# A change to a kernel

A Trainium2 kernel in raw Bass. Each change is traced through the code before it is run; then its result is given, and at the end why.

## The inputs

From the reference program:

~~~python
kernel_name = 'mk_sandwich_d1_jaxref_r8_fc14f4'
~~~

The reference program's inputs, by name, type and shape:

~~~text
L0_attn_hidden_states: float32 [2, 1024, 512]
L0_attn_w_in: float32 [1284, 512]
L0_attn_conv_w: float32 [768, 4]
L0_attn_conv_b: float32 [768]
L0_attn_A_log: float32 [4]
L0_attn_D: float32 [4]
L0_attn_dt_bias: float32 [4]
L0_attn_w_out: float32 [512, 512]
L0_attn_ln1_w: float32 [512]
L0_attn_ln2_w: float32 [512]
L0_attn_gate_w: float32 [1792, 512]
L0_attn_up_w: float32 [1792, 512]
L0_attn_down_w: float32 [512, 1792]
L0_ffn_W_res: float32 [16, 512]
L0_ffn_W_pre: float32 [4, 512]
L0_ffn_W_post: float32 [4, 512]
L0_ffn_H_res_base: float32 [4, 4]
L0_ffn_H_pre_base: float32 [4]
L0_ffn_H_post_base: float32 [4]
L0_ffn_gate: float32 [1]
L0_ffn_W_branch: float32 [128, 128]
~~~

## The kernel

This version passes the check below. Parts that the changes do not touch are left out, as marked.

~~~python
from contextlib import ExitStack
import concourse.bass as bass
from concourse import mybir
F32 = mybir.dt.float32
F32R = mybir.dt.float32r
ACT = mybir.ActivationFunctionType
ALU = mybir.AluOpType
AX = mybir.AxisListType
P = 128
D = 512
KD = D // P
H = 4
INTER = 1792
NJ = INTER // P
TOK = 2048
BATCHES = 2
TA = 256
CA = TA // P
NA = TOK // TA
TB = 512
CB = TB // P
NB = TOK // TB
# ... lines 23 to 26 left out
NLOG = 24
SINK = 50
# ... lines 29 to 31 left out
SHIFT = 80.0
SCALE_UP = 5.5406223843935098e34
# ... lines 34 to 40 stand in the diff
    names = " ".join("bcde"[:len(ap.shape) - 2])
    return ap[bass.ds(m, 1)].rearrange(f"a p {names} -> (a p) {names}") if len(ap.shape) == 3 else \
        ap[bass.ds(m, 1)].squeeze(0)
class Steps:
    def __init__(self, eng, sem, per_tile):
        self.eng, self.sem, self.per_tile, self.k, self.m = eng, sem, per_tile, 0, 0
    def begin(self, m):
        self.m, self.k = m, 0
    def done(self, ins):
        ins.then_inc(self.sem, 1)
        self.k += 1
    def wait(self, back=0):
        self.eng.wait_ge(self.sem, self.m * self.per_tile + (self.k - back))
    def end(self):
        assert self.k == self.per_tile, (self.k, self.per_tile)
def heads(ap):
    return ap.rearrange("p (h q) -> p h q", h=H)
def mamba_mlp_mhc(nc, x, w_in, w_dt, conv_w, conv_b, w_out, gate_w, up_w, down_w, ln_w,
# ... lines 59 to 64 left out
    out_b = out.rearrange("(m t p) d -> m p t d", t=CB, p=P)
    h_scr_b = h_scr.rearrange("(m u) p t d -> m u p t d", u=2)
    h2t_scr_b = h2t_scr.rearrange("(m u) p k q -> m u p k q", u=2)
    with ExitStack() as whole:
        def sem(name):
            return whole.enter_context(nc.semaphore(name))
        def sb(stack, name, shape, dt=F32):
            return stack.enter_context(nc.sbuf_tensor(name, shape, dt))
        ident = sb(whole, "ident", [P, P])
# ... lines 74 to 76 left out
        halfc = sb(whole, "halfc", [P, CB])
        idle = sb(whole, "idle", [P, 1])
        epsc = sb(whole, "epsc", [P, CB])
        epsm = sb(whole, "epsm", [P, CB])
        gate_hi = sb(whole, "gate_hi", [P, NJ, KD * P], F32R)
        gate_lo = sb(whole, "gate_lo", [P, NJ, KD * P], F32R)
        banks = [whole.enter_context(nc.psum_tensor(f"bank{i}", [P, 512], F32)) for i in range(8)]
        with ExitStack() as st:
# ... lines 85 to 203 left out
            with nc.Block() as block:
                @block.sync
                def _(sp):
# ... lines 207 to 214 left out
                    for n, (kind, a, c0, w) in enumerate(pieces):
                        if n >= 2:
                            sp.wait_ge(wlo, n - 1)
                        src = w_in[:, a, c0:c0 + w] if kind == "in" else gate_w[:, a, :]
                        sp.dma_start(w_raw[:, n % 2, 0:w], src).then_inc(wraw_in[n % 2], 16)
                    def load_x(m, q):
                        sp.wait_ge(u_ready, (m - 2) * CA + CA)
                        sp.dma_start(x_t[:, q, :, :], at_tile(x_a, m)).then_inc(x_in[q], 16)
                    def store(m):
                        sp.wait_ge(h2_ready, m * CA + CA)
                        sp.dma_start(at_tile(h_scr, m), h[:, :, :]).then_inc(a_out, 16)
                        sp.wait_ge(h2t_ready, m * 2 + 2)
                        sp.dma_start(at_tile(h2t_scr, m), h2t[:, :, :]).then_inc(a_out, 16)
# ... lines 228 to 334 left out
                def _(act):
# ... lines 336 to 396 left out
                    for n_, (kind, r, c0, w) in enumerate(pieces):
                        act.wait_ge(wraw_in[n_ % 2], 16 * (n_ // 2 + 1))
                        if kind == "in":
                            a.activation(win_hi[:, r, c0:c0 + w], w_raw[:, n_ % 2, 0:w], ACT.Copy,
                                         scale=ln_sb[:, r:r + 1]).then_inc(whi, 1)
                        else:
                            for k in range(KD):
                                ins = a.activation(gate_hi[:, r, k * P:k * P + P],
                                                   w_raw[:, n_ % 2, k * P:k * P + P], ACT.Copy,
                                                   scale=ln_sb[:, KD + k:KD + k + 1])
# ... lines 407 to 451 left out
                def _(dve):
# ... lines 453 to 493 left out
                    def conv(m, q, g):
# ... lines 495 to 499 left out
                        for tap in range(TAPS - 1, -1, -1):
                            for ch in (2 * g, 2 * g + 1):
                                src = xraw[:, ch, tap:tap + TA]
# ... lines 503 to 510 left out
                    def xbc_silu(m, q):
                        dve.wait_ge(xtanh, m + 1)
                        flat = xbc[:, q, :, :].rearrange("p c q -> p (c q)")
# ... lines 514 to 586 left out
                    def state_update(m, q, c):
                        dve.wait_ge(st_done, m * CA + c + 1)
                        dve.wait_ge(cd_ready, m * CA + c + 1)
                        last = q == 1 and c == CA - 1
                        for hh in range(H):
                            ins = v.scalar_tensor_tensor(state[:, hh * P:hh * P + P], state[:, hh * P:hh * P + P],
# ... lines 593 to 613 left out
                    for n_, (kind, r, c0, w) in enumerate(pieces):
# ... lines 615 to 620 left out
                        else:
                            for k in range(KD):
                                ins = v.scalar_tensor_tensor(gate_lo[:, r, k * P:k * P + P],
# ... lines 624 to 628 left out
                        if n_ == PIN - 1:
                            dve.wait_ge(su_a, 3)
                            for k in range(KD):
                                ins = v.scalar_tensor_tensor(wdt_lo[:, k, :], wdt_raw[:, k, :],
# ... lines 633 to 680 left out
                def _(pe):
                    t_ = nc.tensor
# ... lines 683 to 694 left out
                    def in_proj(m, q, g):
# ... lines 696 to 702 left out
                        bank = b_ip[(q + g) % 2]
# ... lines 704 to 802 left out
        with ExitStack() as st:
# ... lines 804 to 809 left out
            hm = sb(st, "hm", [P, CB, D])
            x1 = sb(st, "x1", [P, CB, D])
            xn = sb(st, "xn", [P, CB, D])
# ... lines 813 to 843 stand in the diff
            k_in = sem("b_constants_loaded")
            ur_in = [sem("up_raw_loaded_0"), sem("up_raw_loaded_1")]
# ... lines 846 to 850 left out
            xb_in = sem("x_again_loaded")
            hh_ready = sem("h2_hi_ready")
# ... lines 853 to 860 stand in the diff
            c_step = sem("mhc_vector_steps")
            mom_b = sem("mlp_output_moments_ready")
# ... lines 863 to 867 left out
            xn_ready = sem("streams_ready")
            xt_done = sem("streams_transposed")
            xt_ready = sem("streams_transpose_copied")
            lg_done = sem("logits_done")
            sm_in = sem("softmax_inputs_ready")
            sm_exp = sem("softmax_exps_ready")
            z_in = sem("sinkhorn_inputs_ready")
            z_exp = sem("sinkhorn_exps_ready")
            xp_ready = sem("x_pre_ready")
            xpt_done = sem("x_pre_transposed")
            xpt_ready = sem("x_pre_transpose_copied")
            br_done = sem("branch_product_done")
            mom_f = sem("mix_moments_ready")
# ... lines 881 to 887 stand in the diff
                    def load_h2(m):
                        if not (isinstance(m, int) and m == 0):
                            sp.wait_ge(hl_ready, m * KD)
                        for uu in range(2):
                            sp.dma_start(h2_raw[:, :, uu * TA:uu * TA + TA],
                                         at_tile(h2t_scr_b[:, uu], m)).then_inc(h2_in, 16)
                    def load_hm(m):
                        if not (isinstance(m, int) and m == 0):
                            sp.wait_ge(x1_ready, m * CB)
                        for uu in range(2):
                            sp.dma_start(hm[:, 2 * uu:2 * uu + 2, :], at_tile(h_scr_b[:, uu], m))\
                                .then_inc(hm_in, 16)
                    def load_x(m):
                        if not (isinstance(m, int) and m == 0):
                            sp.wait_ge(fin, m * CB)
                        sp.dma_start(x1[:, :, :], at_tile(x_b, m)).then_inc(xb_in, 16)
# ... lines 904 to 910 stand in the diff
                    for j in range(NJ):
                        if j >= 2:
                            sp.wait_ge(up_l, j - 1)
                        sp.dma_start(up_raw[:, j % 2, :], up_w[:, j, :]).then_inc(ur_in[j % 2], 16)
# ... lines 915 to 928 stand in the diff
                    def out_scale(m):
                        pool.wait_ge(mom_b, m * CB + CB)
                        g.tensor_tensor(bv[:, :], bm[:, :, 1], epsc[:, :], ALU.add).then_inc(lnb, 1)
                        pool.wait_ge(lnb, m * 2 + 1)
                        g.tensor_tensor(br[:, :], bv[:, :], halfc[:, :], ALU.pow).then_inc(lnb, 1)
                    def x1_add(m):
                        pool.wait_ge(xb_in, m * 16 + 16)
                        for t in range(CB):
                            pool.wait_ge(nb_ready, m * CB + t + 1)
                            g.tensor_tensor(x1[:, t, :], x1[:, t, :], hm[:, t, :], ALU.add).then_inc(x1_ready, 1)
                    def x1_scales(m):
# ... lines 940 to 943 left out
                        s.wait()
                        s.done(g.tensor_tensor(br[:, :], bv[:, :], halfc[:, :], ALU.pow))
                        s.wait()
                        s.done(g.tensor_tensor(bq[:, :], br[:, :], br[:, :], ALU.mult))
                        s.wait()
                        s.done(g.tensor_tensor(bq[:, :], bq[:, :], bm[:, :, 1], ALU.mult))
                        s.wait()
                        s.done(g.tensor_tensor(bq[:, :], bq[:, :], epsm[:, :], ALU.add))
# ... lines 952 to 976 stand in the diff
                def _(act):
                    a = nc.scalar
                    for j in range(NJ):
# ... lines 980 to 984 left out
                        if j == 0:
                            a.activation(sg[:, 0:1], rows_sb[:, 16:17], ACT.Exp, scale=-1.0).then_inc(b_su, 1)
# ... lines 987 to 989 left out
                    def h2_high(m):
                        act.wait_ge(h2_in, m * 32 + 32)
# ... lines 992 to 1002 stand in the diff
                        if not (isinstance(m, int) and i == 0):
                            act.wait_ge(lg_done, i)
                        a.copy(tr[:, :], b_tr[:, :]).then_inc(xt_ready, 1)
                    def softmax_exp(m):
# ... lines 1007 to 1015 stand in the diff
                        act.wait_ge(xpt_done, i + 1)
                        if t > 0:
                            act.wait_ge(br_done, i)
# ... lines 1019 to 1037 stand in the diff
                        body(m, True, True, m - 1)
                    body(0, False, True, NB - 1)
                @block.vector
                def _(dve):
                    v = nc.vector
                    PER = CSTEPS
                    for j in range(NJ):
                        dve.wait_ge(up_h, j + 1)
                        for k in range(KD):
                            ins = v.scalar_tensor_tensor(up_lo[:, j, k * P:k * P + P],
# ... lines 1048 to 1066 left out
                    after(v.tensor_scalar(sg[:, 3:4], sg[:, 2:3], -1.0, 1.0, ALU.mult, ALU.add))
                    after(v.memset(eye[:, :, :, :], 0.0))
                    for i in range(4):
                        after(v.tensor_scalar(eye[:, i, :, i], eye[:, i, :, i], sg[:, 3:4], None, ALU.add))
                    def h2_low(m):
                        for k in range(KD):
# ... lines 1073 to 1089 stand in the diff
                        dve.wait_ge(hm_in, m * 32 + 32)
                        for t in range(CB):
                            v.tensor_tensor(hm[:, t, :], b_down[t][:, :], hm[:, t, :], ALU.add)\
                                .then_inc(mo_ready, 1)
                    s = Steps(dve, c_step, PER)
                    def step(ins, wait=True):
                        s.done(ins)
                        if wait:
                            s.wait()
                    def norm_out(m):
                        for t in range(CB):
                            dve.wait_ge(mo_ready, m * CB + t + 1)
                            step(v.bn_stats(b6[:, t, :], hm[:, t, :]), wait=False)
                        s.wait()
                        v.memset(idle[:, :], 0.0)
                        for t in range(CB):
                            v.bn_aggr(bm[:, t, :], b6[:, t, :]).then_inc(mom_b, 1)
                        dve.wait_ge(lnb, m * 2 + 2)
                        for t in range(CB):
                            v.tensor_scalar(hm[:, t, :], hm[:, t, :], bm[:, t, 0:1], br[:, t:t + 1],
                                            ALU.subtract, ALU.mult).then_inc(nb_ready, 1)
# ... lines 1111 to 1122 left out
                    def logits(m):
                        dve.wait_ge(lnx, m * 6 + 6)
                        dve.wait_ge(lg_done, m * CB + CB)
                        for t in range(CB):
                            step(v.scalar_tensor_tensor(lg[:, t, :], b_lg[:, t * NLOG:(t + 1) * NLOG],
                                                        bx[:, t:t + 1], rows_sb[:, 17:17 + NLOG],
                                                        ALU.mult, ALU.add), wait=(t == CB - 1))
                        pp = lg[:, :, 16:24].rearrange("p t (s j) -> p t s j", s=2)
                        sm4 = sm[:, :, :].rearrange("p t (s j) -> p t s j", s=2)
                        mx = smx[:, :, :].rearrange("p t (s o) -> p t s o", o=1)
# ... lines 1133 to 1154 stand in the diff
                        dve.wait_ge(sm_exp, m + 1)
                        step(v.tensor_reduce(smx[:, :, :], sm4, AX.X, ALU.add))
                        step(v.reciprocal(smx[:, :, :], smx[:, :, :]))
# ... lines 1158 to 1222 stand in the diff
                            k = halves[0]
                            if k % 2 == 0:
                                sink_row()
# ... lines 1226 to 1276 stand in the diff
                                n += 1
# ... lines 1278 to 1288 stand in the diff
                            pe.wait_ge(up_l, j + 1)
                        if not (isinstance(m, int) and i == 0):
                            pe.wait_ge(glu_ready, i)
                        product(m, j, b_up, up_hi, up_lo, up_done)
                    def down(m, j):
                        i = m * NJ + j
                        pe.wait_ge(glu_ready, i + 1)
                        if j == 0:
                            if isinstance(m, int) and m == 0:
                                pe.wait_ge(k_in, 16 * (2 + NJ))
                            else:
                                pe.wait_ge(mo_ready, m * CB)
                        for t in range(CB):
# ... lines 1302 to 1342 stand in the diff
                    with pe.Fori(1, NB) as m:
                        body(m, True, True, m - 1, False)
                    body(0, False, True, NB - 1, False)
# ... lines 1346 to 1384 left out
~~~

## The check

Each version is built for the chip and then run in the instruction-level simulator with its race detector on. The run must end, and the outputs must be finite and agree with the reference within bounds. A version can fail by a data race, a semaphore race, a deadlock, NaN or inf, wrong values, a read of memory that it has not written, or a refusal by the build. The simulator fills memory that was never written with NaN and refuses most reads of bytes that still belong to an earlier tile. The race detector takes semaphore waits and drains, with what follows from them, as order. Queue order serves between TensorE's matmuls and transposes, except in the row-tile case below; on another engine it does not order a compute instruction's write after an earlier compute instruction's read, whatever the distance. It also counts as data races, when nothing orders them, two engines on one PSUM bank and 32-partition quadrant, reads included; two matmuls from different row tiles of one tiling mode into one bank and quadrant; and two Pool instructions in which different Q7 cores both read or both write the same 16 partitions, the cores being counted from each operand's start partition. A wait on an engine's compute instruction covers its earlier compute instructions. Most reads of SBUF or PSUM bytes last written under another tensor's name are refused, padding included.

## Change 1, to the kernel above

~~~diff
--- before.py
+++ after.py
@@ -34,7 +34,7 @@
 LN1P_TERMS = 8
 SU_G = 14
 SU_V = 4
-CSTEPS = 2 * CB + (2 * CB + 4) + 6 + 3 * (2 * SINK - 1) + 1 + CB * (3 + 16 + 4 + 1)
+CSTEPS = 2 * CB + (2 * CB + 7) + 3 + 6 + 6 * (2 * SINK - 1) + 3 * CB + 16 * (CB - 1) + CB
 def at_tile(ap, m):
     if isinstance(m, int):
         return ap[m]
@@ -813,31 +813,31 @@
             th = sb(st, "th", [P, TB])
             glu = sb(st, "glu", [P, 2, TB])
             tr = sb(st, "tr", [P, D])
-            mix = sb(st, "mix", [P, 2, D])
+            prod = tr
+            mix = sb(st, "mix", [P, CB, D])
             up_raw = mix
             wlog = sb(st, "wlog", [P, KD, NLOG])
             wbr = sb(st, "wbr", [P, P])
-            xpre = sb(st, "xpre", [P, P])
             sg = sb(st, "sg", [P, 4])
-            eye = sb(st, "eye", [P, 4, CB, 4])
+            eye = sb(st, "eye", [P, 4, 2, 4])
             b6 = sb(st, "b6", [P, CB, 6])
             bm = sb(st, "bm", [P, CB, 2])
             bv = sb(st, "bv", [P, CB])
             br = sb(st, "br", [P, CB])
             bq = sb(st, "bq", [P, CB])
             bx = sb(st, "bx", [P, CB])
-            f6 = sb(st, "f6", [P, 2, 6])
-            fm = sb(st, "fm", [P, 2, 2])
-            fv = sb(st, "fv", [P, 2])
-            fr = sb(st, "fr", [P, 2])
+            f6 = sb(st, "f6", [P, CB, 6])
+            fm = sb(st, "fm", [P, CB, 2])
+            fv = sb(st, "fv", [P, CB])
+            fr = sb(st, "fr", [P, CB])
             lg = sb(st, "lg", [P, CB, NLOG])
             sm = sb(st, "sm", [P, CB, 8])
             smx = sb(st, "smx", [P, CB, 2])
-            zl = sb(st, "zl", [P, 4, CB, 4])
-            ze = sb(st, "ze", [P, 4, CB, 4])
-            pm = sb(st, "pm", [P, 4, CB, 4])
-            rowv = sb(st, "rowv", [P, 4, CB])
-            colv = sb(st, "colv", [P, CB, 4])
+            zl = sb(st, "zl", [P, 2, 4, 2, 4])
+            ze = sb(st, "ze", [P, 2, 4, 2, 4])
+            pm = sb(st, "pm", [P, 2, 4, 2, 4])
+            rowv = sb(st, "rowv", [P, 2, 4, 2])
+            colv = sb(st, "colv", [P, 2, 2, 4])
             b_gate, b_up = banks[0], banks[1]
             b_down = banks[2:6]
             b_tr, b_lg = banks[6], banks[7]
@@ -853,8 +853,7 @@
             hl_ready = sem("h2_lo_ready")
             gate_done = sem("gate_product_done")
             up_done = sem("up_product_done")
-            th_ready = sem("gate_tanh_ready")
-            s1_ready = sem("gate_silu_ready")
+            th_ready = sem("gate_silu_ready")
             glu_ready = sem("glu_ready")
             down_done = sem("down_product_done")
             mo_ready = sem("mlp_output_ready")
@@ -881,7 +880,10 @@
             lnf = sem("mix_scale_ready")
             fin_n = sem("mix_normalized")
             fin = sem("tile_output_ready")
-            b_out = [sem("even_outputs_stored"), sem("odd_outputs_stored")]
+            hres_ready = sem("stream_mixers_ready")
+            ym_ready = sem("branch_share_ready")
+            pool_mix = sem("gpsimd_mixing_steps")
+            b_out = sem("outputs_stored")
             with nc.Block() as block:
                 @block.sync
                 def _(sp):
@@ -904,7 +906,7 @@
                     def store(m):
                         for t in range(CB):
                             sp.wait_ge(fin, m * CB + t + 1)
-                            sp.dma_start(at_tile(out_b[:, :, t], m), mix[:, t % 2, :]).then_inc(b_out[t % 2], 16)
+                            sp.dma_start(at_tile(out_b[:, :, t], m), mix[:, t, :]).then_inc(b_out, 16)
                     load_h2(0)
                     sp.dma_start(wlog[:, :, :], w_logit).then_inc(k_in, 16)
                     sp.dma_start(wbr[:, :], w_branch).then_inc(k_in, 16)
@@ -915,14 +917,17 @@
                         sp.dma_start(down_sb[:, j, :], down_w[:, j, :]).then_inc(k_in, 16)
                     load_hm(0)
                     load_x(0)
-                    with sp.Fori(1, NB) as m:
-                        load_h2(m)
+                    load_h2(1)
+                    with sp.Fori(1, NB - 1) as m:
                         load_hm(m)
+                        load_h2(m + 1)
                         store(m - 1)
                         load_x(m)
+                    load_hm(NB - 1)
+                    store(NB - 2)
+                    load_x(NB - 1)
                     store(NB - 1)
-                    for half in b_out:
-                        sp.wait_ge(half, 16 * TOK // P // 2)
+                    sp.wait_ge(b_out, 16 * TOK // P)
                 @block.gpsimd
                 def _(pool):
                     g = nc.gpsimd
@@ -952,25 +957,43 @@
                         s.wait()
                         s.done(g.tensor_tensor(bx[:, :], bq[:, :], halfc[:, :], ALU.pow))
                         s.end()
+                    def pool_mixing(m):
+                        t = CB - 1
+                        s = Steps(pool, pool_mix, 8)
+                        s.begin(m)
+                        pool.wait_ge(hres_ready, m * 2 + 2)
+                        pool.wait_ge(ym_ready, m * CB + CB)
+                        for jj in range(4):
+                            hcol = pm[:, t // 2, :, t % 2, jj:jj + 1].broadcast_to([P, 4, P])
+                            xj = xn[:, t, jj * P:jj * P + P].rearrange("p (o q) -> p o q", o=1).broadcast_to([P, 4, P])
+                            if jj > 0:
+                                s.wait()
+                            s.done(g.tensor_tensor(heads(prod[:, :]), xj, hcol, ALU.mult))
+                            s.wait()
+                            s.done(g.tensor_tensor(mix[:, t, :], mix[:, t, :], prod[:, :], ALU.add))
+                        s.end()
                     def mix_scale(m, t):
                         i = m * CB + t
                         pool.wait_ge(mom_f, i + 1)
-                        g.tensor_tensor(fv[:, t % 2:t % 2 + 1], fm[:, t % 2, 1:2], epsc[:, 0:1], ALU.add)\
+                        g.tensor_tensor(fv[:, t:t + 1], fm[:, t, 1:2], epsc[:, 0:1], ALU.add)\
                             .then_inc(lnf, 1)
                         pool.wait_ge(lnf, i * 2 + 1)
-                        g.tensor_tensor(fr[:, t % 2:t % 2 + 1], fv[:, t % 2:t % 2 + 1], halfc[:, 0:1], ALU.pow)\
+                        g.tensor_tensor(fr[:, t:t + 1], fv[:, t:t + 1], halfc[:, 0:1], ALU.pow)\
                             .then_inc(lnf, 1)
                     def final_add(m, t):
                         pool.wait_ge(fin_n, m * CB + t + 1)
-                        g.tensor_tensor(mix[:, t % 2, :], mix[:, t % 2, :], x1[:, t, :], ALU.add)\
+                        g.tensor_tensor(mix[:, t, :], mix[:, t, :], x1[:, t, :], ALU.add)\
                             .then_inc(fin, 1)
                     def mhc(m):
                         out_scale(m)
                         x1_add(m)
                         x1_scales(m)
+                        pool_mixing(m)
                         for t in range(CB):
                             mix_scale(m, t)
-                            final_add(m, t)
+                            if t > 0:
+                                final_add(m, t - 1)
+                        final_add(m, CB - 1)
                     with pool.Fori(0, NB) as m:
                         mhc(m)
                 @block.scalar
@@ -992,11 +1015,11 @@
                         act.wait_ge(up_done, m * NJ)
                         for k in range(KD):
                             a.copy(h2_hi[:, k, :], h2_raw[:, k, :]).then_inc(hh_ready, 1)
-                    def gate_tanh(m, j):
+                    def gate_silu(m, j):
                         act.wait_ge(gate_done, m * NJ + j + 1)
                         if not (isinstance(m, int) and m * NJ + j == 0):
                             act.wait_ge(glu_ready, m * NJ + j)
-                        a.activation(th[:, :], b_gate[:, :], ACT.Tanh, scale=0.5).then_inc(th_ready, 1)
+                        a.activation(th[:, :], b_gate[:, :], ACT.Silu).then_inc(th_ready, 1)
                     def tr_copy(m, t):
                         i = m * CB + t
                         act.wait_ge(xt_done, i + 1)
@@ -1007,9 +1030,9 @@
                         act.wait_ge(sm_in, m + 1)
                         a.activation(sm[:, :, :], sm[:, :, :], ACT.Exp).then_inc(sm_exp, 1)
                     def sink_exp(m):
-                        act.wait_ge(z_in, m + 1)
+                        act.wait_ge(z_in, m * 2 + 2)
                         a.activation(ze[:, :, :, :], zl[:, :, :, :], ACT.Exp).then_inc(z_exp, 1)
-                        act.wait_ge(z_in, m + 1)
+                        act.wait_ge(z_in, m * 2 + 2)
                         a.activation(pm[:, :, :, :], pm[:, :, :, :], ACT.Exp).then_inc(z_exp, 1)
                     def xpre_copy(m, t):
                         i = m * CB + t
@@ -1019,19 +1042,29 @@
                         else:
                             act.wait_ge(lg_done, i + CB)
                         a.copy(tr[:, 0:P], b_lg[:, 0:P]).then_inc(xpt_ready, 1)
+                    def branch_share(m, t):
+                        i = m * CB + t
+                        act.wait_ge(br_done, i + 1)
+                        for ii in range(4):
+                            ins = a.activation(mix[:, t, ii * P:ii * P + P], b_lg[:, P:2 * P], ACT.Copy,
+                                               scale=sm[:, t, 4 + ii:5 + ii])
+                        ins.then_inc(ym_ready, 1)
                     def body(m, mlp, mhc, c):
                         for j in range(NJ):
+                            if mhc and j == 2:
+                                tr_copy(c, 0)
                             if mlp:
-                                gate_tanh(m, j)
+                                gate_silu(m, j)
                             if mhc:
                                 if j == 2:
-                                    for t in range(CB):
+                                    for t in range(1, CB):
                                         tr_copy(c, t)
                                 if j == 3:
                                     softmax_exp(c)
                                     sink_exp(c)
-                                if j >= 10:
-                                    xpre_copy(c, j - 10)
+                                if 5 <= j < 5 + CB:
+                                    xpre_copy(c, j - 5)
+                                    branch_share(c, j - 5)
                     body(0, True, False, 0)
                     with act.Fori(1, NB) as m:
                         h2_high(m)
@@ -1073,17 +1106,13 @@
                             dve.wait_ge(hh_ready, m * KD + k + 1)
                             v.tensor_tensor(h2_lo[:, k, :], h2_raw[:, k, :], h2_hi[:, k, :].bitcast(F32),
                                             ALU.subtract).then_inc(hl_ready, 1)
-                    def gate_silu(m, j):
-                        dve.wait_ge(th_ready, m * NJ + j + 1)
-                        v.scalar_tensor_tensor(th[:, :], th[:, :], 1.0, b_gate[:, :], ALU.add, ALU.mult)\
-                            .then_inc(s1_ready, 1)
                     def gate_up(m, j):
                         i = m * NJ + j
+                        dve.wait_ge(th_ready, i + 1)
                         dve.wait_ge(up_done, i + 1)
-                        dve.wait_ge(s1_ready, i + 1)
                         if not (isinstance(m, int) and i < 2):
                             dve.wait_ge(down_done, i - 1)
-                        v.scalar_tensor_tensor(glu[:, j % 2, :], th[:, :], 0.5, b_up[:, :], ALU.mult, ALU.mult)\
+                        v.tensor_tensor(glu[:, j % 2, :], th[:, :], b_up[:, :], ALU.mult)\
                             .then_inc(glu_ready, 1)
                     def mlp_out(m):
                         dve.wait_ge(down_done, m * NJ + NJ)
@@ -1133,22 +1162,30 @@
                         step(v.tensor_reduce(smx[:, :, :], pp, AX.X, ALU.max))
                         v.tensor_tensor(sm4, pp, mx.broadcast_to([P, CB, 2, 4]), ALU.subtract).then_inc(sm_in, 1)
                         for t in range(CB):
-                            step(v.tensor_scalar(zl[:, :, t, :], lg[:, t, 0:16].rearrange("p (i j) -> p i j", i=4),
+                            step(v.tensor_scalar(zl[:, t // 2, :, t % 2, :],
+                                                 lg[:, t, 0:16].rearrange("p (i j) -> p i j", i=4),
                                                  10.0, None, ALU.mult), wait=(t == CB - 1))
-                        step(v.tensor_reduce(rowv[:, :, :], zl[:, :, :, :], AX.X, ALU.max))
-                        step(v.tensor_tensor(zl[:, :, :, :], zl[:, :, :, :],
-                                             rowv[:, :, :].rearrange("p i (t o) -> p i t o", o=1)
-                                             .broadcast_to([P, 4, CB, 4]), ALU.subtract))
-                        step(v.tensor_reduce(colv[:, :, :], zl[:, :, :, :].rearrange("p i t j -> p t j i"),
-                                             AX.X, ALU.max))
-                        cb = colv[:, :, :].rearrange("p (o t) j -> p o (t j)", o=1).broadcast_to([P, 4, 4 * CB])
-                        v.scalar_tensor_tensor(pm[:, :, :, :].rearrange("p i t j -> p i (t j)"),
-                                               zl[:, :, :, :].rearrange("p i t j -> p i (t j)"), SHIFT, cb,
-                                               ALU.add, ALU.subtract).then_inc(z_in, 1)
-                    pit = pm[:, :, :, :].rearrange("p i t j -> p (i t) j")
-                    pij = pm[:, :, :, :].rearrange("p i t j -> p i (t j)")
-                    row_b = rowv[:, :, :].rearrange("p i (t o) -> p (i t) o", o=1).broadcast_to([P, 4 * CB, 4])
-                    col_b = colv[:, :, :].rearrange("p (o t) j -> p o (t j)", o=1).broadcast_to([P, 4, 4 * CB])
+                        both(lambda c: v.tensor_reduce(rowv[:, c, :, :], zl[:, c, :, :, :], AX.X, ALU.max))
+                        both(lambda c: v.tensor_tensor(by_row(zl, c), by_row(zl, c), row_b(c), ALU.subtract))
+                        both(lambda c: v.tensor_reduce(colv[:, c, :, :], by_col(zl, c), AX.X, ALU.max))
+                        s.wait()
+                        for c in range(2):
+                            v.scalar_tensor_tensor(flat_i(pm, c), flat_i(zl, c), SHIFT, col_b(c),
+                                                   ALU.add, ALU.subtract).then_inc(z_in, 1)
+                    def flat_i(z, c):
+                        return z[:, c, :, :, :].rearrange("p i t j -> p i (t j)")
+                    def by_row(z, c):
+                        return z[:, c, :, :, :].rearrange("p i t j -> p (i t) j")
+                    def by_col(z, c):
+                        return z[:, c, :, :, :].rearrange("p i t j -> p t j i")
+                    def row_b(c):
+                        return rowv[:, c, :, :].rearrange("p i (t o) -> p (i t) o", o=1).broadcast_to([P, 8, 4])
+                    def col_b(c):
+                        return colv[:, c, :, :].rearrange("p (o t) j -> p o (t j)", o=1).broadcast_to([P, 4, 8])
+                    def both(op):
+                        for c in range(2):
+                            s.wait(1)
+                            s.done(op(c))
                     def softmax_finish(m):
                         sm4 = sm[:, :, :].rearrange("p t (s j) -> p t s j", s=2)
                         mx = smx[:, :, :].rearrange("p t (s o) -> p t s o", o=1)
@@ -1158,65 +1195,67 @@
                         step(v.tensor_tensor(sm4, sm4, mx.broadcast_to([P, CB, 2, 4]), ALU.mult))
                     def sink_first(m):
                         dve.wait_ge(z_exp, m * 2 + 1)
-                        step(v.tensor_reduce(rowv[:, :, :], ze[:, :, :, :], AX.X, ALU.add))
-                        step(v.reciprocal(rowv[:, :, :], rowv[:, :, :]))
+                        both(lambda c: v.tensor_reduce(rowv[:, c, :, :], ze[:, c, :, :, :], AX.X, ALU.add))
+                        both(lambda c: v.reciprocal(rowv[:, c, :, :], rowv[:, c, :, :]))
                         dve.wait_ge(z_exp, m * 2 + 2)
-                        step(v.tensor_tensor(pit, pit, row_b, ALU.mult))
+                        both(lambda c: v.tensor_tensor(by_row(pm, c), by_row(pm, c), row_b(c), ALU.mult))
                     def sink_row():
-                        step(v.tensor_reduce(rowv[:, :, :], pm[:, :, :, :], AX.X, ALU.add))
-                        step(v.reciprocal(rowv[:, :, :], rowv[:, :, :]))
-                        step(v.scalar_tensor_tensor(pit, row_b, SCALE_UP, pit, ALU.mult, ALU.mult))
+                        both(lambda c: v.tensor_reduce(rowv[:, c, :, :], pm[:, c, :, :, :], AX.X, ALU.add))
+                        both(lambda c: v.reciprocal(rowv[:, c, :, :], rowv[:, c, :, :]))
+                        both(lambda c: v.scalar_tensor_tensor(by_row(pm, c), row_b(c), SCALE_UP, by_row(pm, c),
+                                                              ALU.mult, ALU.mult))
                     def sink_col(last=False):
-                        step(v.tensor_reduce(colv[:, :, :], pm[:, :, :, :].rearrange("p i t j -> p t j i"),
-                                             AX.X, ALU.add))
-                        step(v.reciprocal(colv[:, :, :], colv[:, :, :]))
-                        step(v.scalar_tensor_tensor(pij, col_b, 1.0 if last else SCALE_UP, pij,
-                                                    ALU.mult, ALU.mult))
-                    def sink_end():
-                        flat = pm[:, :, :, :].rearrange("p i t j -> p (i t j)")
-                        step(v.scalar_tensor_tensor(flat, flat, sg[:, 2:3],
-                                                    eye[:, :, :, :].rearrange("p i t j -> p (i t j)"),
-                                                    ALU.mult, ALU.add))
-                    def x_pre(m, t):
-                        i = m * CB + t
-                        if not (isinstance(m, int) and i == 0):
-                            dve.wait_ge(xpt_done, i)
-                        for n4 in range(4):
-                            src, wgt = xn[:, t, n4 * P:n4 * P + P], sm[:, t, n4:n4 + 1]
-                            if n4 == 0:
-                                step(v.tensor_scalar(xpre[:, :], src, wgt, None, ALU.mult))
-                            elif n4 < 3:
-                                step(v.scalar_tensor_tensor(xpre[:, :], src, wgt, xpre[:, :], ALU.mult, ALU.add))
-                            else:
-                                v.scalar_tensor_tensor(xpre[:, :], src, wgt, xpre[:, :], ALU.mult, ALU.add)\
-                                    .then_inc(xp_ready, 1)
+                        both(lambda c: v.tensor_reduce(colv[:, c, :, :], by_col(pm, c), AX.X, ALU.add))
+                        both(lambda c: v.reciprocal(colv[:, c, :, :], colv[:, c, :, :]))
+                        both(lambda c: v.scalar_tensor_tensor(flat_i(pm, c), col_b(c), 1.0 if last else SCALE_UP,
+                                                              flat_i(pm, c), ALU.mult, ALU.mult))
+                    def sink_end(m):
+                        s.wait()
+                        for c in range(2):
+                            flat = pm[:, c, :, :, :].rearrange("p i t j -> p (i t j)")
+                            v.scalar_tensor_tensor(flat, flat, sg[:, 2:3],
+                                                   eye[:, :, :, :].rearrange("p i t j -> p (i t j)"),
+                                                   ALU.mult, ALU.add).then_inc(hres_ready, 1)
+                        dve.wait_ge(hres_ready, m * 2 + 2)
+                    def x_pre(m):
+                        if not (isinstance(m, int) and m == 0):
+                            dve.wait_ge(b_out, m * 16 * CB)
+                        for t0 in range(0, CB, 2):
+                            for n4 in range(4):
+                                for t in (t0, t0 + 1):
+                                    src, wgt = xn[:, t, n4 * P:n4 * P + P], sm[:, t, n4:n4 + 1]
+                                    if n4 == 0:
+                                        s.done(v.tensor_scalar(mix[:, t, 0:P], src, wgt, None, ALU.mult))
+                                        continue
+                                    s.wait(1 if n4 < 3 or t == t0 else 0)
+                                    ins = v.scalar_tensor_tensor(mix[:, t, 0:P], src, wgt, mix[:, t, 0:P],
+                                                                 ALU.mult, ALU.add)
+                                    if n4 < 3:
+                                        s.done(ins)
+                                    else:
+                                        ins.then_inc(xp_ready, 1)
+                    def mix_stats(m, t):
+                        step(v.bn_stats(f6[:, t, :], mix[:, t, :]), wait=False)
+                        s.wait()
+                        v.memset(idle[:, :], 0.0)
+                        v.bn_aggr(fm[:, t, :], f6[:, t, :]).then_inc(mom_f, 1)
                     def mixing(m, t):
-                        i = m * CB + t
-                        dve.wait_ge(b_out[t % 2], (m * 2 + t // 2) * 16)
+                        dve.wait_ge(ym_ready, m * CB + t + 1)
                         for jj in range(4):
                             for ii in range(4):
-                                dst = mix[:, t % 2, ii * P:ii * P + P]
-                                src, wgt = xn[:, t, jj * P:jj * P + P], pm[:, ii, t, jj:jj + 1]
-                                if jj == 0:
-                                    step(v.tensor_scalar(dst, src, wgt, None, ALU.mult), wait=False)
-                                else:
+                                dst = mix[:, t, ii * P:ii * P + P]
+                                if jj > 0:
                                     s.wait(3)
-                                    step(v.scalar_tensor_tensor(dst, src, wgt, dst, ALU.mult, ALU.add), wait=False)
-                        dve.wait_ge(br_done, i + 1)
-                        for ii in range(4):
-                            dst = mix[:, t % 2, ii * P:ii * P + P]
-                            s.wait(3)
-                            step(v.scalar_tensor_tensor(dst, b_lg[:, P:2 * P], sm[:, t, 4 + ii:5 + ii], dst,
-                                                        ALU.mult, ALU.add), wait=(ii == 3))
-                        step(v.bn_stats(f6[:, t % 2, :], mix[:, t % 2, :]), wait=False)
-                        s.wait()
-                        v.memset(idle[:, :], 0.0)
-                        v.bn_aggr(fm[:, t % 2, :], f6[:, t % 2, :]).then_inc(mom_f, 1)
+                                step(v.scalar_tensor_tensor(dst, xn[:, t, jj * P:jj * P + P],
+                                                            pm[:, t // 2, ii, t % 2, jj:jj + 1], dst,
+                                                            ALU.mult, ALU.add), wait=False)
+                        s.wait()
+                        mix_stats(m, t)
                     def mix_norm(m, t):
                         i = m * CB + t
                         dve.wait_ge(lnf, i * 2 + 2)
-                        v.tensor_scalar(mix[:, t % 2, :], mix[:, t % 2, :], fm[:, t % 2, 0:1],
-                                        fr[:, t % 2:t % 2 + 1], ALU.subtract, ALU.mult).then_inc(fin_n, 1)
+                        v.tensor_scalar(mix[:, t, :], mix[:, t, :], fm[:, t, 0:1],
+                                        fr[:, t:t + 1], ALU.subtract, ALU.mult).then_inc(fin_n, 1)
                     halves = [0]
                     def sinkhorn(upto):
                         while halves[0] < min(upto, 2 * SINK):
@@ -1226,51 +1265,56 @@
                             else:
                                 sink_col(last=(k == 2 * SINK - 1))
                             halves[0] += 1
+                    PACE = {3: 8, 4: 15, **{j: min(2 * SINK, 15 + 12 * (j - 4) + 1) for j in range(5, 12)}}
                     def body(m, mlp, mhc, c):
                         s.begin(c)
                         for j in range(NJ):
+                            if mhc and j == 0:
+                                norm_out(c)
                             if mlp:
-                                gate_silu(m, j)
+                                gate_up(m, j)
                             if mhc:
                                 if j == 0:
-                                    norm_out(c)
-                                if j == 1:
                                     streams(c)
+                                if j == 2:
+                                    logits(c)
                                 if j == 3:
-                                    logits(c)
-                                if j == 4:
                                     softmax_finish(c)
                                     sink_first(c)
                                     halves[0] = 1
-                                if 4 <= j <= 10:
-                                    sinkhorn(1 + 14 * (j - 4) + 7)
-                            if mlp:
-                                gate_up(m, j)
-                            if mhc:
-                                if 4 <= j <= 10:
-                                    sinkhorn(1 + 14 * (j - 4) + 14)
-                                if j == 10:
+                                if j in PACE:
+                                    sinkhorn(PACE[j])
+                                if j == 4:
+                                    x_pre(c)
+                                if j == 11:
                                     sinkhorn(2 * SINK)
-                                    sink_end()
-                                if j >= 10:
-                                    x_pre(c, j - 10)
-                                    mixing(c, j - 10)
-                                    mix_norm(c, j - 10)
+                                    sink_end(c)
+                                if j == 12:
+                                    mixing(c, 0)
+                                    mixing(c, 1)
+                                if j == 13:
+                                    mixing(c, 2)
+                                    dve.wait_ge(pool_mix, c * 8 + 8)
+                                    mix_stats(c, CB - 1)
+                                    for t in range(CB):
+                                        mix_norm(c, t)
                         if mhc:
                             s.end()
-                        if mlp:
-                            mlp_out(m)
                     body(0, True, False, 0)
                     with dve.Fori(1, NB) as m:
                         h2_low(m)
+                        mlp_out(m - 1)
                         body(m, True, True, m - 1)
+                    mlp_out(NB - 1)
                     body(0, False, True, NB - 1)
                 @block.tensor
                 def _(pe):
                     t_ = nc.tensor
-                    def product(m, j, bank, w_hi, w_lo, signal):
+                    def product(m, j, bank, w_hi, w_lo, signal, fresh=False):
                         n = 0
                         for k in range(KD):
+                            if fresh:
+                                pe.wait_ge(hl_ready, m * KD + k + 1)
                             for wv, hv in ((w_hi, h2_hi), (w_lo, h2_hi), (w_hi, h2_lo)):
                                 ins = t_.matmul(bank[:, :], wv[:, j, k * P:k * P + P], hv[:, k, :],
                                                 start=(n == 0), stop=(n == 3 * KD - 1))
@@ -1278,11 +1322,9 @@
                         ins.then_inc(signal, 1)
                     def gate(m, j):
                         i = m * NJ + j
-                        if j == 0:
-                            pe.wait_ge(hl_ready, m * KD + KD)
                         if not (isinstance(m, int) and i == 0):
-                            pe.wait_ge(s1_ready, i)
-                        product(m, j, b_gate, gate_hi, gate_lo, gate_done)
+                            pe.wait_ge(th_ready, i)
+                        product(m, j, b_gate, gate_hi, gate_lo, gate_done, j == 0)
                     def up(m, j, first):
                         i = m * NJ + j
                         if first:
@@ -1302,41 +1344,60 @@
                             ins = t_.matmul(b_down[t][:, :], glu[:, j % 2, t * P:t * P + P], down_sb[:, j, :],
                                             start=(j == 0), stop=(j == NJ - 1))
                         ins.then_inc(down_done, 1)
-                    def stream_logits(c):
-                        for t in range(CB):
-                            i = c * CB + t
-                            pe.wait_ge(xn_ready, i + 1)
-                            if t > 0:
-                                pe.wait_ge(xt_ready, i)
-                            elif not (isinstance(c, int) and c == 0):
-                                pe.wait_ge(fin_n, i)
-                            for k in range(KD):
-                                ins = t_.transpose(b_tr[:, k * P:k * P + P], xn[:, t, k * P:k * P + P], ident[:, :])
-                            ins.then_inc(xt_done, 1)
-                            pe.wait_ge(xt_ready, i + 1)
-                            for k in range(KD):
-                                ins = t_.matmul(b_lg[:, t * NLOG:(t + 1) * NLOG], tr[:, k * P:k * P + P],
-                                                wlog[:, k, :], start=(k == 0), stop=(k == KD - 1))
-                            ins.then_inc(lg_done, 1)
-                    def branch(c, t):
+                    def stream_transpose(c, t):
+                        i = c * CB + t
+                        pe.wait_ge(xn_ready, i + 1)
+                        if not (isinstance(c, int) and i == 0):
+                            pe.wait_ge(xt_ready, i)
+                        for k in range(KD):
+                            ins = t_.transpose(b_tr[:, k * P:k * P + P], xn[:, t, k * P:k * P + P], ident[:, :])
+                        ins.then_inc(xt_done, 1)
+                    def stream_logits(c, t):
+                        i = c * CB + t
+                        if t == 0 and not (isinstance(c, int) and c == 0):
+                            pe.wait_ge(ym_ready, i)
+                        pe.wait_ge(xt_ready, i + 1)
+                        for k in range(KD):
+                            ins = t_.matmul(b_lg[:, t * NLOG:(t + 1) * NLOG], tr[:, k * P:k * P + P],
+                                            wlog[:, k, :], start=(k == 0), stop=(k == KD - 1))
+                        ins.then_inc(lg_done, 1)
+                    def branch_transpose(c, t):
                         i = c * CB + t
                         pe.wait_ge(xp_ready, i + 1)
-                        pe.wait_ge(fin_n, i) if t > 0 else None
-                        t_.transpose(b_lg[:, 0:P], xpre[:, :], ident[:, :]).then_inc(xpt_done, 1)
-                        pe.wait_ge(xpt_ready, i + 1)
+                        if t > 0:
+                            pe.wait_ge(ym_ready, i)
+                        t_.transpose(b_lg[:, 0:P], mix[:, t, 0:P], ident[:, :]).then_inc(xpt_done, 1)
+                    def branch(c, t):
+                        pe.wait_ge(xpt_ready, c * CB + t + 1)
                         t_.matmul(b_lg[:, P:2 * P], tr[:, 0:P], wbr[:, :], start=True, stop=True)\
                             .then_inc(br_done, 1)
                     def body(m, mlp, mhc, c, first):
                         for j in range(NJ):
+                            if mhc and j == 2:
+                                stream_transpose(c, 0)
                             if mlp:
                                 gate(m, j)
+                            if mhc:
+                                if j == 2:
+                                    stream_logits(c, 0)
+                                    stream_transpose(c, 1)
+                                if j == 3:
+                                    stream_logits(c, 3)
+                                if 5 <= j < 5 + CB:
+                                    branch_transpose(c, j - 5)
+                            if mlp:
                                 up(m, j, first)
-                                if j > 0:
-                                    down(m, j - 1)
+                            if mhc:
+                                if j == 2:
+                                    stream_logits(c, 1)
+                                    stream_transpose(c, 2)
+                                if 5 <= j < 5 + CB:
+                                    branch(c, j - 5)
+                            if mlp and j > 0:
+                                down(m, j - 1)
                             if mhc and j == 2:
-                                stream_logits(c)
-                            if mhc and j >= 10:
-                                branch(c, j - 10)
+                                stream_logits(c, 2)
+                                stream_transpose(c, 3)
                         if mlp:
                             down(m, NJ - 1)
                     body(0, True, False, 0, True)
~~~

### Trace

1. The diff, in order.
- `CSTEPS`: new step total on `c_step`.
- Buffers: `prod = tr`; `mix` 2 to 4 slots of D; `xpre` gone; `f6`, `fm`, `fv`, `fr` to CB slots; `zl`, `ze`, `pm` (now `[P,2,4,2,4]`), `rowv`, `colv` split into two chains; `eye` halved.
- Semaphores: `s1_ready` gone; `hres_ready`, `ym_ready`, `pool_mix` new; `b_out` single.
- sync: `load_h2` one tile earlier; stores from `mix[:, t, :]`.
- gpsimd: `pool_mixing` for slot 3 of each tile; `mix_scale` and `final_add` interleaved.
- scalar: Silu into `th`; `branch_share` from bank 7; new places for copies.
- vector: `gate_silu` gone, two-chain Sinkhorn, `x_pre` into `mix`, `mixing` on top of the branch share, `mlp_out` one body later.
- tensor: waits per k for gate 0; transposes and logits interleaved; branch at j=5..8.

2. Does the step total agree with `s.end()`? norm_out and streams: the old total gives 2*CB=8. Logits: 4 + 1 + 4 + three `both` pairs = 15. softmax_finish 3, sink_first 6. Halves 1..99 at 6 each = 594. x_pre: n4=0,1,2 per t = 12. mixing: 16*3=48. mix_stats 4. Sum 690. `CSTEPS` = 8+15+3+6+594+12+48+4 = 690. Equal.

3. Does `both` leave a chain unordered? Steps A0, A1, B0, B1: before B0 k=2, `s.wait(1)` waits for 1, so A0 is complete; before B1 it waits for 2, so A1. Between sinkhorn pieces x_pre adds 12 steps, so older results are complete. After the z_in writes, `colv` is rewritten only after `z_exp`, which follows `z_in >= 2m+2`. The last halves meet `s.wait()` in sink_end. `PACE` ends at 100 at j=11, so k runs 1..99 and k=99 is the last column. Ordered.

4. Shapes. `by_row` is [P,8,4] with strides 4 and 1; `row_b` [P,8,1] broadcast; `flat_i` [P,4,8] with `col_b` [P,1,8] broadcast; reduce of `by_col` [P,2,4,4] gives [P,2,4]. For t=3, `pm[:, 1, :, 1, jj:jj+1]` is [P,4,1], broadcast to [P,4,128], like `heads(prod)`. It multiplies stream jj by mixer entry (i, jj), as the vector version does. `eye[:, i, :, i]` is the i=j diagonal for two tokens, used for each chain. All agree.

5. x_pre accumulation. For t0 at n4=3, k has advanced 6 and `s.wait(1)` covers step 5, its n4=2; for t0+1 the wait 0 covers step 6. The `mix` slots of tile c are rewritten after `b_out >= c*64`, all four stores of each earlier tile. Could a later store fill that count? store(c) needs `fin` of tile c, which needs this x_pre. No. For c=0 the alias `up_raw` was loaded by DMA and read by scalar and vector; `up_h` and later completed vector steps order those. The name is the same tensor.

6. `mix` on several engines. tensor transposes `mix[:, t, 0:P]` after `xp_ready`; scalar overwrites all 512 columns after `br_done`, which comes after the transpose; vector adds after `ym_ready >= c*4+t+1`. Slot 3: gpsimd waits `ym_ready >= 4c+4`, vector waits `pool_mix >= 8c+8` before its bn_stats. In `mixing`, `s.wait(3)` covers the step four back, the same ii. `sm` is read by scalar until `ym_ready`, and rewritten only next body. Closed.

7. Does `prod = tr` collide? tr is last read by tensor in branch(c,3), then br_done, scalar, ym_ready, gpsimd. The next write is tr_copy(c+1,0): it waits xt_done, hence xn_ready from streams(c+1), which vector issues after `dve.wait_ge(pool_mix, ...)`. That same wait protects xn and pm from the next tile's writes. gpsimd's steps are 2 per jj, 8 in all, each dependent pair with `s.wait()`. All its operands are SBUF from partition 0, so each Q7 core keeps its own partitions.

8. Bank 7. Logits t=0 waits `ym_ready >= 4c`, so the old branch reads are over. Vector reads logits after four `lg_done`; branch_transpose waits xp_ready, later on vector. scalar reads 0:P, then `xpt_ready` lets the branch matmul write; scalar reads P:2P, then `ym_ready >= i` lets the next transpose write. Each start flag clears bits for the bank, not data, as the Trainium skill's PSUM page says, and no two groups are open at once. Bank 6: each transpose waits the previous `xt_ready`. Bank 0: only scalar reads it, and tensor waits `th_ready >= i`. Bank 1: `glu_ready`.

9. Deadlock at j=2. tensor: transpose 0 needs xn from vector j=0; gate 2; logits 0 needs tr_copy 0, placed before gate_silu 2. tr_copy 3 needs transpose 3, after down(m,1), which needs gate_up 1 only. Vector's logits(c) at j=2 needs logits 3 at tensor j=3, after gate 3, which needs silu 2, issued before tr_copy 1. No cycle. j=5: silu 5 needs gate_up 4, ahead of x_pre; branch 0 needs up 5, needing glu 4. No cycle; j=8 is alike.

10. Tail of a tile. gpsimd: scale 0, scale 1, add 0, scale 2, add 1, scale 3, add 2, add 3. Vector runs all stats, then norms 0..3. Norm 0 needs scale 0; add 0 needs norm 0; scale 2 follows; norm 2 then passes; norm 3 needs scale 3 after add 1. It drains.

11. sync with NB=4. load_h2(1) waits hl_ready 4. Trip m=1: load_hm(1) waits x1_ready 4, load_h2(2) waits hl_ready 8 from the top of body 1, store(0), load_x(1). Trip 2: hl_ready 12. After the loop: hm 3, store 2, x 3, store 3, b_out 256 = 16 stores. mlp_out(m-1) at the top of body m reads the banks before down(m,0), which waits `mo_ready >= 4m`; `hm` is reloaded only after x1_ready 4m. Body 3,False finds mlp_out(3) before it. Body 0 runs no mixing.

12. Is `th` right? silu(g)*up replaces 0.5*(tanh(g/2)+1)*g*up, the same value; the skill's ScalarE page lists Silu. The tensor_tensor has one PSUM input. branch_share uses Copy with a [P,1] scale, a form already in the kernel.

13. Space: `mix` adds 4096 B; xpre and eye give back 640; f6, fm, fv, fr add 80. Large buffers in bytes, taking the left-out lines 804 to 809 as up_hi, up_lo, down_sb, h2_raw, h2_hi, h2_lo: 57344 gate, 57344 up, 28672 down, 24576 h2, 24576 hm/x1/xn, 2048 th, 4096 glu, 2048 tr, 8192 mix, 512 ident, 384 wlog, 512 wbr = 210304. Small ones with 32-byte rounding are about 2048+128+256+32, taking rows_sb as 64 columns and ln_sb as 8 = 212768, against about 212,800. It fits by under 100 B, but the sizes at lines 74 to 76 are left out, so this stays a risk, not a finding.

14. Weighing: no race, cycle or count fault follows from the printed lines. The riskiest access is gpsimd's write of `prod` over `tr`, closed by `ym_ready` before and `dve.wait_ge(pool_mix, c * 8 + 8)` after. What remains is the narrow space total and the builder's handling of Silu. The forecast is a pass.

Verdict before the run: it passes the check (chance of passing: 80 in 100).

### Result

The version passed the check.

## Why change 1 passed

A near version failed with a data race:

~~~text
RaceCondition: Single-core race (core 0)
READ(pm) without proper synchronization with prior op WRITE(pm) which is DVE instruction #1001, but this READ is only synchronized with DVE instructions through #1000.
Prior Instruction I-3853 : DVE TensorScalarPtr out=[dt.float32@pm_set+32:[[64, 128], [1, 32]]] in=[dt.float32@zl_set+32:[[64, 128], [1, 32]], 80, dt.float32@colv_set+8:[[16, 128], [0, 4], [1, 8]]] op0=AluOpType.add reverse0=False op1=AluOpType.subtract reverse1=False apply_transpose=False is_tensor_scalar_addr=False is_scalar_tensor_tensor=True is_tensor_tensor_scan=False negate_second_output=False  update:S[sinkhorn_inputs_ready]++1
[cut]
~~~

From that version to this one:

~~~diff
--- before.py
+++ after.py
@@ -1031,7 +1031,7 @@
                         a.activation(sm[:, :, :], sm[:, :, :], ACT.Exp).then_inc(sm_exp, 1)
                     def sink_exp(m):
-                        act.wait_ge(z_in, m + 1)
+                        act.wait_ge(z_in, m * 2 + 2)
                         a.activation(ze[:, :, :, :], zl[:, :, :, :], ACT.Exp).then_inc(z_exp, 1)
-                        act.wait_ge(z_in, m + 1)
+                        act.wait_ge(z_in, m * 2 + 2)
                         a.activation(pm[:, :, :, :], pm[:, :, :, :], ACT.Exp).then_inc(z_exp, 1)
                     def xpre_copy(m, t):
~~~

The easiest place to break is the handoff to `sink_exp`. After the split into two chains, `logits` ends with `for c in range(2):` and a `then_inc(z_in, 1)` on each write of `pm[:, c]`, so `z_in` rises by 2 per tile instead of 1. Each `ACT.Exp` still covers both chains in one instruction. The wait `act.wait_ge(z_in, m * 2 + 2)` therefore has to count both writes, and it does.

The near version kept `m + 1`. At m = 0 that is 1, met by chain 0 alone. The message fits: the READ of `pm` is ordered only through DVE #1000, and the unordered write #1001 goes to `pm_set+32` from `zl_set+32`, which is chain 1. The reader is not named; likely it is the in-place Exp on `pm`. The first Exp reads `zl`, whose last writes precede an `s.wait()` that vector makes before either `z_in` increment. At m = 1 the old target 2 is already met by tile 0, so it would cover neither new write (not run as a separate case).

The deciding rule comes from the checker's description and the code: only waits and drains, with what follows from them, give order across engines, and a target that is to order a read must count every increment, earlier tiles' included, up to the last write that the consumer reads. In the kernel before the change `m + 1` was right, because a single instruction wrote all of `pm`.

The trace in hindsight. The forecast was right. The nearest to the deciding point is step 3, which says `colv` is rewritten only after `z_exp`, "which follows `z_in >= 2m+2`". It uses that target for `colv` but never counts the two increments against the single Exp over `pm`, and step 1 omits the changed wait. Step 14 names `prod` over `tr` as the riskiest access instead. Recounted: 690 steps, 256 for `b_out`, 212768 bytes against about 212,800, leaving under 100. The space sum in step 13 rested on left-out lines, both 804 to 809 and 74 to 76. The pass settles that doubt and the one about the build taking Silu; it says nothing about a run on the chip.

To carry over. When one producing instruction is split into several that each raise the same semaphore, recount every wait on it per tile, for the first tile and a later one, against all the bytes the consumer reads.
